# Splitting the conditioning projection's bias-and-ReLU (the fill of qT) between VectorE and ScalarE

A Trainium2 kernel in raw Bass, reviewed for correctness before it was run.

## The reference

~~~python
import numpy as np
import jax
import jax.numpy as jnp
def _softmax(x, axis=-1):
    return jax.nn.softmax(x, axis=axis)
def _gelu(x):
    return jax.nn.gelu(x, approximate=True)
def _silu(x):
    return jax.nn.silu(x)
def _sigmoid(x):
    return jax.nn.sigmoid(x)
def _layernorm(x, axis=-1, eps=1e-05):
    m = jnp.mean(x, axis=axis, keepdims=True)
    v = jnp.var(x, axis=axis, keepdims=True)
    return (x - m) / jnp.sqrt(v + eps)
def _scatter_add(tgt, idx, src, axis=0):
    return tgt.at[idx].add(src)
def _segment_sum(src, seg, n):
    return jax.ops.segment_sum(src, seg, n)
kernel_name = 'mk_adaln_ffn_d1_seqx_r8_f71a4a'
def setup_inputs(seed: int=0):
    np.random.seed(seed)
    _w = jnp.asarray
    def _rec_inputs():
        import jax
        import jax.numpy as jnp
        _rk = jax.random.key(seed)
        x = -8.015e-05 + 0.9999 * jax.random.normal(jax.random.fold_in(_rk, 1), (128, 32, 256), jnp.float32)
        _lenS = 32 - jax.random.randint(jax.random.fold_in(_rk, 7), (128,), 0, max(1, 32 // 4) + 1, jnp.int32)
        _lenS2 = 32 - jax.random.randint(jax.random.fold_in(_rk, 8), (128,), 0, max(1, 32 // 4) + 1, jnp.int32)
        cond_1024 = 0.00191187 + 0.999416 * jax.random.normal(jax.random.fold_in(_rk, 11), (128, 128), jnp.float32)
        return (x, cond_1024)
    x, cond_1024 = _rec_inputs()
    def _L0_cond_setup():
        import jax, jax.numpy as jnp
        import numpy as np
        B, N, V_DIM, Q_DIM = (32, 100, 256, 128)
        key = jax.random.key(seed)
        k1, k2, k3, k4 = jax.random.split(key, 4)
        v = jax.random.normal(k1, (B, N, V_DIM), dtype=jnp.float32)
        q = jax.random.normal(k2, (B, Q_DIM), dtype=jnp.float32)
        W3 = jax.random.normal(k3, (Q_DIM, V_DIM), dtype=jnp.float32) * (1.0 / np.sqrt(Q_DIM))
        b3 = jnp.zeros((V_DIM,), dtype=jnp.float32)
        W2 = jax.random.normal(k4, (V_DIM, V_DIM), dtype=jnp.float32) * (1.0 / np.sqrt(V_DIM))
        b2 = jnp.zeros((V_DIM,), dtype=jnp.float32)
        return {'v': v, 'q': q, 'W3': W3, 'b3': b3, 'W2': W2, 'b2': b2}
    _L0_cond_all = _L0_cond_setup()
    _L0_cond_in = {k: v for k, v in _L0_cond_all.items() if k in ('W3', 'b3', 'W2', 'b2')}
    del _L0_cond_all
    def _L0_ffn_setup():
        import jax, jax.numpy as jnp
        import numpy as np
        D_MODEL = 256
        HIDDEN = int(2 * D_MODEL * 4 / 3)
        def ternary_quant(w):
            s = jnp.mean(jnp.abs(w))
            q = jnp.clip(jnp.round(w / s), -1.0, 1.0) * s
            return w + jax.lax.stop_gradient(q - w)
        key = jax.random.key(seed)
        k0, k1, k2, k3 = jax.random.split(key, 4)
        x = jax.random.normal(k0, (4, 512, D_MODEL), dtype=jnp.float32)
        std_in = 1.0 / np.sqrt(D_MODEL)
        std_h = 1.0 / np.sqrt(HIDDEN)
        w1 = jax.random.uniform(k1, (HIDDEN, D_MODEL), jnp.float32, -std_in, std_in)
        w3 = jax.random.uniform(k2, (HIDDEN, D_MODEL), jnp.float32, -std_in, std_in)
        w2 = jax.random.uniform(k3, (D_MODEL, HIDDEN), jnp.float32, -std_h, std_h)
        return {'x': x, 'w1': w1, 'w3': w3, 'w2': w2}
    _L0_ffn_all = _L0_ffn_setup()
    _L0_ffn_in = {k: v for k, v in _L0_ffn_all.items() if k in ('w1', 'w3', 'w2')}
    del _L0_ffn_all
    return {'x': x, 'cond_1024': cond_1024, 'L0_cond_W3': _L0_cond_in['W3'], 'L0_cond_b3': _L0_cond_in['b3'], 'L0_cond_W2': _L0_cond_in['W2'], 'L0_cond_b2': _L0_cond_in['b2'], 'L0_ffn_w1': _L0_ffn_in['w1'], 'L0_ffn_w3': _L0_ffn_in['w3'], 'L0_ffn_w2': _L0_ffn_in['w2']}
def reference(x, cond_1024, L0_cond_W3, L0_cond_b3, L0_cond_W2, L0_cond_b2, L0_ffn_w1, L0_ffn_w3, L0_ffn_w2):
    import jax
    import jax.numpy as jnp
    def _L0_cond_ref(v, q, W3, b3, W2, b2):
        import jax, jax.numpy as jnp
        import numpy as np
        B, N, V_DIM, Q_DIM = (32, 100, 256, 128)
        q_emb = jax.nn.relu(q @ W3 + b3)
        n = v.shape[1]
        v_sum = jnp.sum(v, axis=1, keepdims=True)
        x = (n * v + v_sum) * q_emb[:, None, :]
        return jax.nn.relu(x @ W2 + b2)
    def _L0_ffn_ref(x, w1, w3, w2):
        import jax, jax.numpy as jnp
        import numpy as np
        D_MODEL = 256
        HIDDEN = int(2 * D_MODEL * 4 / 3)
        def ternary_quant(w):
            s = jnp.mean(jnp.abs(w))
            q = jnp.clip(jnp.round(w / s), -1.0, 1.0) * s
            return w + jax.lax.stop_gradient(q - w)
        w1q = ternary_quant(w1)
        w3q = ternary_quant(w3)
        w2q = ternary_quant(w2)
        h1 = jnp.einsum('bsd,hd->bsh', x, w1q)
        h3 = jnp.einsum('bsd,hd->bsh', x, w3q)
        g = jax.nn.silu(h1) * h3
        return jnp.einsum('bsh,dh->bsd', g, w2q)
    x = x + _L0_ffn_ref(_L0_cond_ref(x, cond_1024, L0_cond_W3, L0_cond_b3, L0_cond_W2, L0_cond_b2), L0_ffn_w1, L0_ffn_w3, L0_ffn_w2)
    return x
_drawn_inputs = setup_inputs
def setup_inputs(seed=0):
    import zlib
    import numpy as np
    out = dict(_drawn_inputs(seed))
    spreads = {'L0_cond_b3': (0.0, 0.1), 'L0_cond_b2': (0.0, 0.8)}
    factors = {}
    for name, (base, spread) in spreads.items():
        noise = np.random.default_rng([zlib.crc32(name.encode()), seed]).standard_normal(out[name].shape)
        drawn = base * np.exp(spread * noise) if base else spread * noise
        out[name] = jnp.asarray(drawn.astype(out[name].dtype))
    for name, factor in factors.items():
        out[name] = (out[name] * factor).astype(out[name].dtype)
    return out
~~~

## The kernel before

This version passed the check below.

~~~python
from contextlib import ExitStack
import concourse.bass as bass
from concourse import mybir
F32 = mybir.dt.float32
F32R = mybir.dt.float32r
BF16 = mybir.dt.bfloat16
ALU = mybir.AluOpType
ACT = mybir.ActivationFunctionType
AX = mybir.AxisListType
P = 128
WARM_UP = 5
BANK = 512
def adaln_ternary_ffn_kernel(nc, x, cond, W3, b3, W2, b2, w1, w3, w2, out):
    B, S, D = x.shape
    Q = cond.shape[1]
    H = w1.shape[0]
    DC = D // P
    HC = H // P
    HR = H - HC * P
    HR2 = 64
    RM = HR2 + HR
    W2_HALF = (HC + 1) // 2
    STEPS = HC + 1
    PARTS = [range(0, 2), range(2, STEPS)]
    LOADED = STEPS // 2
    GT = BANK
    NG = B * S // GT
    TT = GT // P
    HALVES = 2
    NH = NG * HALVES
    HT = GT // HALVES
    HB = HT // S
    HTT = TT // HALVES
    AHEAD = 2
    EARLY = AHEAD * HALVES
    SUMMED = (1, 2)
    NCT = 4
    SUM_AT = range(STEPS + 2, (NG - 1) * STEPS, STEPS)
    FIRST_OUT = 5
    TURNED = range(NG - 1)
    NC = 4
    BT = 32
    QB = P // BT
    HTB = HT // BT
    W_COUNT = float(H * D)
    assert B == P and Q == P and HR <= HR2 and RM <= P and NG == 8 and HT % S == 0 and DC == 2 and STEPS == 6 and EARLY == 4 and S == BT and len(SUM_AT) == NG - AHEAD
    x_v = x.rearrange("b s d -> (b s) d").rearrange("(g t p) d -> g p t d", t=TT, p=P)
    x_b = x.rearrange("b s d -> (b s) d").rearrange("(n b t) (c q e) -> n q t c b e", b=HTB, t=BT, c=DC, e=BT)
    out_b = out.rearrange("b s d -> (b s) d").rearrange("(g b t) (c q e) -> g q t c b e", b=GT // BT, t=BT, c=DC, e=BT)
    out_v = out.rearrange("b s d -> (b s) d").rearrange("(g t p) d -> g p t d", t=TT, p=P)
    with ExitStack() as ctx:
        def sb(name, shape, dt):
            return ctx.enter_context(nc.sbuf_tensor(name, shape, dt))
        def sem(name):
            return ctx.enter_context(nc.semaphore(name))
        cond_sb = sb("cond_sb", [P, Q], F32)
        b_rows = sb("b_rows", [2 * DC, P], F32)
        condT = sb("condT", [P, B], F32)
        b_cols = sb("b_cols", [P, 2 * DC], F32)
        b3_col = [b_cols[:, c:c + 1] for c in range(DC)]
        b2_col = [b_cols[:, DC + c:DC + c + 1] for c in range(DC)]
        W3_sb = sb("W3_sb", [P, D], F32)
        W2_sb = sb("W2_sb", [P, DC, D], F32)
        qT = sb("qT", [P, NH, DC, HB], F32)
        w1_sb = sb("w1_sb", [P, STEPS, D], F32)
        w3_sb = sb("w3_sb", [P, STEPS, D], F32)
        w2_sb = sb("w2_sb", [P, DC, H], F32)
        w1_t = sb("w1_t", [P, STEPS, D], BF16)
        w3_t = sb("w3_t", [P, STEPS, D], BF16)
        w2_t = sb("w2_t", [P, DC, H], BF16)
        abs_sums = sb("abs_sums", [P, 3, 2], F32)
        scales = sb("scales", [P, 3], F32)
        limits = sb("limits", [P, 3], F32)
        inverse = sb("inverse", [P, 3], F32)
        checked = sb("checked", [P, 3], F32)
        out_scale = sb("out_scale", [P, 1], F32)
        T13 = sb("T13", [P, DC, 2 * HC * P + 2 * HR2], F32R)
        T2 = sb("T2", [P, STEPS, D], F32R)
        ident = sb("ident", [P, P], F32)
        ident16 = sb("ident16", [P, P], BF16)
        ones = sb("ones", [P, P], F32)
        mix = sb("mix", [P, P], F32)
        warm = sb("warm", [P, 1], F32)
        xo = sb("xo", [P, AHEAD + 1, TT, D], F32)
        sizes = [sb(f"size{k}", [P, n], F32) for k, n in enumerate((STEPS * D, STEPS * D, DC * H))]
        xb = sb("xb", [P, NH, DC, HT], F32)
        turned = sb("turned", [P, 2, DC, GT], F32)
        xT = sb("xT", [P, 2, DC, HT], F32)
        vsum = sb("vsum", [P, 2, DC * HB], F32)
        y = sb("y", [P, 2, DC, HT], F32)
        x1 = sb("x1", [P, 2, DC, HT], F32)
        ct = sb("ct", [P, NCT, DC, HT], F32)
        c_hi = sb("c_hi", [P, NC, DC, GT], F32R)
        c_lo = sb("c_lo", [P, NC, DC, GT], F32R)
        silu = sb("silu", [P, 2, GT], F32)
        gf = sb("gf", [P, 3, GT], F32)
        g_hi = [sb(f"g_hi{j}", [P, GT], F32R) for j in range(HC)]
        g_lo = [sb(f"g_lo{j}", [P, GT], F32R) for j in range(HC)]
        g_rest = sb("g_rest", [P, GT], F32R)
        bank = ctx.enter_context(nc.psum_tensor("bank", [P, 8, BANK], F32))
        h1 = [bank[:, 2 * s, :] for s in range(2)]
        h3 = [bank[:, 2 * s + 1, :] for s in range(2)]
        o = [bank[:, 4 + b, :].rearrange("p (t d) -> p t d", t=2) for b in range(TT // 2)]
        o_turned = [bank[:, 4 + c, :] for c in range(DC)]
        o_last = bank[:, 6, 0:D]
        condT_ps = bank[:, 4, 0:B]
        b_cols_ps = bank[:, 3, 0:2 * DC]
        qT_ps = bank[:, 5, 0:DC * B].rearrange("p (c b) -> p c b", c=DC)
        sums_ps = [bank[:, b, 0:2] for b in (4, 5, 7)]
        w13_ps = [[bank[:, 2 + k + 2 * part, :].bitcast(BF16)[:, 0:DC * len(PARTS[part]) * P]
                   .rearrange("p (c n) -> p c n", c=DC) for part in range(2)] for k in range(2)]
        w2_ps = [bank[:, 4 + b, :].bitcast(BF16) for b in range(2)]
        def mixed_of(n):
            return bank[:, (6, 0, 2, 0)[n], :]
        def z_of(n):
            b = (7, 1, 7, 6)[n] if n < EARLY else (7, 6)[n % 2]
            return bank[:, b, :].rearrange("p (c n) -> p c n", c=DC)
        got_cond, got_W3, got_W2, got_b = sem("got_cond"), sem("got_W3"), sem("got_W2"), sem("got_b")
        got_w1, got_w3 = [[sem(f"got_w{k}_{part}") for part in range(2)] for k in (1, 3)]
        got_w2 = sem("got_w2")
        got_first = [sem(f"got_first{t}") for t in range(HTT)]
        got_half = [sem(f"got_half{n}") for n in range(1, EARLY)]
        got_blocks = [sem(f"got_blocks{n}") for n in range(NH)]
        got_group = sem("got_group")
        stored = sem("stored")
        turned_stored = [sem(f"turned_stored{s}") for s in range(2)]
        added = sem("added")
        const_ready = sem("const_ready")
        zeroed = sem("zeroed")
        mix_ready = sem("mix_ready")
        first_part_done = sem("first_part_done")
        condT_done, condT_copied = sem("condT_done"), sem("condT_copied")
        b_cols_done, b_cols_copied = sem("b_cols_done"), sem("b_cols_copied")
        q_done, q_ready = sem("q_done"), sem("q_ready")
        abs_done, sums_done, limit_done = sem("abs_done"), sem("sums_done"), sem("limit_done")
        scale_step = sem("scale_step")
        first_abs_done = sem("first_abs_done")
        ternary_done = [sem(f"ternary_done{k}") for k in range(3)]
        checked_done = sem("checked_done")
        first_hi_done, early_hi_done, early_lo_done = sem("first_hi_done"), sem("early_hi_done"), sem("early_lo_done")
        wT_done = sem("wT_done")
        part_done = [sem("w1_part_done"), sem("w3_part_done")]
        T1_copied, T3_copied, T2_copied = sem("T1_copied"), sem("T3_copied"), sem("T2_copied")
        mixed_done, xT_done, vsum_done, y_done, x1_done = sem("mixed_done"), sem("xT_done"), sem("vsum_done"), sem("y_done"), sem("x1_done")
        z_done, relu_done, c_hi_done, c_lo_done = sem("z_done"), sem("relu_done"), sem("c_hi_done"), sem("c_lo_done")
        h1_done, h3_done = sem("h1_done"), sem("h3_done")
        silu_done, g_done, g_hi_done, g_lo_done = sem("silu_done"), sem("g_done"), sem("g_hi_done"), sem("g_lo_done")
        o_done = [sem(f"o_done{b}") for b in range(2)]
        o_free = [sem(f"o_free{b}") for b in range(2)]
        block = ctx.enter_context(nc.Block())
        def by_batch(ap):
            return ap.rearrange("p (b s) -> p b s", s=S)
        def flat(ap):
            return ap.rearrange("p c n -> p (c n)")
        def over_sequence(ap):
            return ap.unsqueeze(2).broadcast_to([P, DC * HB, S])
        def half_of(tensor, n):
            return tensor[:, n // HALVES % NC, :, n % HALVES * HT:(n % HALVES + 1) * HT]
        def kept(g):
            return xo[:, min(g, AHEAD)]
        def rows_of(j):
            return slice(0, P) if j < HC else slice(0, HR)
        def summed_at(m):
            return (SUM_AT.index(m) + AHEAD) * HALVES if m in SUM_AT else None
        @block.sync
        def _(sp):
            for free in o_free:
                sp.sem_inc(free, 1)
            def load_half(n):
                g, h = n // HALVES, n % HALVES
                sp.dma_start(kept(g)[:, h * HTT:(h + 1) * HTT], x_v[g, :, h * HTT:(h + 1) * HTT]).then_inc(got_half[n - 1], 16)
            def load_w13(w_sb, w, got):
                cut = LOADED * P
                sp.dma_start(w_sb[:, 0:LOADED, :], w[0:cut, :].rearrange("(j p) d -> p j d", p=P)).then_inc(got[0], 16)
                sp.dma_start(w_sb[:, LOADED:HC, :], w[cut:HC * P, :].rearrange("(j p) d -> p j d", p=P)).then_inc(got[1], 16)
                sp.dma_start(w_sb[0:HR, HC, :], w[HC * P:H, :]).then_inc(got[1], 16)
            sp.dma_start(kept(0)[:, 0], x_v[0, :, 0]).then_inc(got_first[0], 16)
            sp.dma_start(W3_sb[:], W3).then_inc(got_W3, 16)
            sp.dma_start(kept(0)[:, 1], x_v[0, :, 1]).then_inc(got_first[1], 16)
            load_half(1)
            sp.dma_start(W2_sb[:], W2.rearrange("(c p) n -> p c n", p=P)).then_inc(got_W2, 16)
            load_half(2)
            sp.wait_ge(zeroed, 2)
            load_w13(w1_sb, w1, got_w1)
            load_half(3)
            load_w13(w3_sb, w3, got_w3)
            sp.dma_start(w2_sb[:], w2.rearrange("(c p) h -> p c h", p=P)).then_inc(got_w2, 16)
            def load_blocks(n):
                for q in range(QB):
                    sp.dma_start(xb[q * BT:(q + 1) * BT, n].rearrange("t c (b e) -> t c b e", e=BT), x_b[n, q]
                                 ).then_inc(got_blocks[n], 16)
            for n in [*range(EARLY, EARLY + 3 * HALVES), *range(EARLY), *range(EARLY + 3 * HALVES, NH)]:
                load_blocks(n)
            sp.dma_start(kept(NG - 1), x_v[NG - 1]).then_inc(got_group, 16)
            for g in TURNED:
                sp.wait_ge(added, DC * (g + 1))
                for q in range(QB):
                    sp.dma_start(out_b[g, q], turned[q * BT:(q + 1) * BT, g % 2].rearrange("t c (b e) -> t c b e", e=BT)
                                 ).then_inc(turned_stored[g % 2], 16)
            for b, t0, t1, n in ((0, 0, 2, 1), (1, 2, 3, 1), (1, 3, 4, 2)):
                sp.wait_ge(o_free[b], NG + n)
                sp.dma_start(out_v[NG - 1, :, t0:t1], kept(NG - 1)[:, t0:t1]).then_inc(stored, 16)
            sp.wait_ge(stored, 16 * (TT // 2 + 1))
            for s in range(2):
                sp.wait_ge(turned_stored[s], 16 * QB * len(TURNED[s::2]))
        @block.gpsimd
        def _(pool):
            nc.gpsimd.memset(ident[:], 0.0).then_inc(const_ready, 1)
            pool.wait_ge(const_ready, 1)
            nc.gpsimd.affine_select(out=ident[:], in_=ident[:], compare_op=ALU.not_equal, fill=1.0, base=0,
                                    pattern=[[-1, P]], channel_multiplier=1).then_inc(const_ready, 1)
            nc.gpsimd.memset(w1_sb[:, HC, :], 0.0).then_inc(zeroed, 1)
            nc.gpsimd.memset(w3_sb[:, HC, :], 0.0).then_inc(zeroed, 1)
            pool.wait_ge(const_ready, 2)
            nc.gpsimd.tensor_copy(ident16[:], ident[:]).then_inc(const_ready, 1)
            nc.gpsimd.memset(ones[:], 1.0).then_inc(const_ready, 1)
            nc.gpsimd.memset(T2[:, HC, :].bitcast(F32), 0.0).then_inc(zeroed, 1)
            nc.gpsimd.memset(g_rest[:].bitcast(F32), 0.0).then_inc(zeroed, 1)
            def scale_by_q(n):
                pool.wait_ge(y_done, n - EARLY + 1 + len(SUMMED))
                pool.wait_ge(z_done, n - 1)
                nc.gpsimd.tensor_tensor(by_batch(flat(x1[:, n % 2])), by_batch(flat(y[:, n % 2])),
                                        over_sequence(flat(qT[:, n])), ALU.mult).then_inc(x1_done, 1)
            def lo_of_c(n):
                pool.wait_ge(c_hi_done, n - EARLY + 1)
                nc.gpsimd.tensor_tensor(half_of(c_lo, n), ct[:, n % NCT], half_of(c_hi, n).bitcast(F32),
                                        ALU.subtract).then_inc(c_lo_done, 1)
            for n in range(HALVES):
                pool.wait_ge(relu_done, DC * (n + 1))
                nc.gpsimd.tensor_copy(half_of(c_hi, n), ct[:, n % NCT]).then_inc(first_hi_done, 1)
            pool.wait_ge(early_lo_done, 1)
            pool.wait_ge(x1_done, EARLY)
            for n in range(1, EARLY):
                if n < HALVES:
                    pool.wait_ge(first_hi_done, n + 1)
                else:
                    pool.wait_ge(early_hi_done, n - HALVES + 1)
                nc.gpsimd.tensor_tensor(half_of(c_lo, n), ct[:, n % NCT], half_of(c_hi, n).bitcast(F32),
                                        ALU.subtract).then_inc(early_lo_done, 1)
            def add_x(g):
                for c in range(DC):
                    pool.wait_ge(o_free[c], g + 2)
                    for h in range(HALVES):
                        pool.wait_ge(got_blocks[g * HALVES + h], 16 * QB)
                    there = turned[:, g % 2, c].rearrange("p (h n) -> p h n", h=HALVES)
                    nc.gpsimd.tensor_tensor(there, there, xb[:, g * HALVES:(g + 1) * HALVES, c], ALU.add).then_inc(added, 1)
            for n in range(EARLY, NH, HALVES):
                for i in range(HALVES):
                    scale_by_q(n + i)
                if n // HALVES > AHEAD:
                    add_x(n // HALVES - AHEAD)
                for i in range(HALVES):
                    lo_of_c(n + i)
            add_x(TURNED[-1])
        @block.scalar
        def _(act):
            act.dma_start(cond_sb[:], cond).then_inc(got_cond, 16)
            act.dma_start(b_rows[0:DC, :], b3.rearrange("(c p) -> c p", p=P)).then_inc(got_b, 16)
            act.dma_start(b_rows[DC:2 * DC, :], b2.rearrange("(c p) -> c p", p=P)).then_inc(got_b, 16)
            act.wait_ge(const_ready, 2)
            nc.scalar.activation(warm[:], ident[:, 0:1], ACT.Silu)
            act.wait_ge(condT_done, 1)
            nc.scalar.copy(condT[:], condT_ps).then_inc(condT_copied, 1)
            act.wait_ge(b_cols_copied, 1)
            def relu(n):
                act.wait_ge(z_done, n + 1)
                if n >= NCT + EARLY:
                    act.wait_ge(c_lo_done, n - NCT - EARLY + 1)
                elif n >= NCT:
                    act.wait_ge(early_lo_done, n - NCT + 1)
                for c in range(DC):
                    nc.scalar.activation(ct[:, n % NCT, c, :], z_of(n)[:, c, :], ACT.Relu, bias=b2_col[c]
                                         ).then_inc(relu_done, 1)
            def hi_of_c(n):
                act.wait_ge(relu_done, DC * (n + 1))
                nc.scalar.copy(half_of(c_hi, n), ct[:, n % NCT]).then_inc(c_hi_done, 1)
            def abs_sum(k, w_sb, part, got, count):
                act.wait_ge(got, count)
                flat_w = w_sb[:].rearrange("p a b -> p (a b)")
                half = LOADED * D if k < 2 else H
                cols = slice(part * half, (part + 1) * half)
                nc.scalar.activation(sizes[k][:, cols], flat_w[:, cols], ACT.Abs,
                                     accum_out=abs_sums[:, k, part:part + 1]).then_inc(abs_done, 1)
            def signs_of_T13(k, part, copied):
                act.wait_ge(part_done[k], part + 1)
                first, whole = PARTS[part][0], len(PARTS[part]) - part
                nc.scalar.activation(T13[:, :, (k * HC + first) * P:(k * HC + first + whole) * P],
                                     w13_ps[k][part][:, :, 0:whole * P], ACT.Sign).then_inc(copied, 1)
                if part:
                    rest = 2 * HC * P + k * HR2
                    nc.scalar.activation(T13[:, :, rest:rest + HR2], w13_ps[k][part][:, :, whole * P:whole * P + HR2],
                                         ACT.Sign).then_inc(copied, 1)
            def signs_of_T2():
                act.wait_ge(wT_done, 1)
                act.wait_ge(zeroed, 4)
                nc.scalar.activation(T2[:, 0:W2_HALF, :],
                                     w2_ps[0][:, 0:W2_HALF * D].rearrange("p (j d) -> p j d", d=D), ACT.Sign
                                     ).then_inc(T2_copied, 1)
            def signs_of_T2_end():
                nc.scalar.activation(T2[:, W2_HALF:HC, :],
                                     w2_ps[1][:, 0:(HC - W2_HALF) * D].rearrange("p (j d) -> p j d", d=D), ACT.Sign
                                     ).then_inc(T2_copied, 1)
                for row in (0, HR2):
                    nc.scalar.activation(T2[row:row + HR, HC, :],
                                         w2_ps[1][0:HR, (HC - W2_HALF) * D:(STEPS - W2_HALF) * D], ACT.Sign
                                         ).then_inc(T2_copied, 1)
            relu(0)
            abs_sum(0, w1_sb, 0, got_w1[0], 16)
            abs_sum(0, w1_sb, 1, got_w1[1], 32)
            relu(1)
            abs_sum(1, w3_sb, 0, got_w3[0], 16)
            abs_sum(1, w3_sb, 1, got_w3[1], 32)
            signs_of_T13(0, 0, T1_copied)
            relu(2)
            signs_of_T13(1, 0, T3_copied)
            abs_sum(2, w2_sb, 1, got_w2, 16)
            def silu_step(m):
                j = m % STEPS
                r = rows_of(j)
                act.wait_ge(h1_done, m + 1)
                if m >= 2:
                    act.wait_ge(g_done, m - 1)
                nc.scalar.activation(silu[r, m % 2, :], h1[j % 2][r], ACT.Silu, scale=checked[r, 0:1]
                                     ).then_inc(silu_done, 1)
            def hi_step(m):
                j = m % STEPS
                act.wait_ge(g_done, m + 1)
                hi = g_hi[j][:] if j < HC else g_rest[0:HR, :]
                nc.scalar.copy(hi, gf[rows_of(j), m % 3, :]).then_inc(g_hi_done, 1)
            act.wait_ge(checked_done, 1)
            silu_step(0)
            relu(3)
            signs_of_T13(0, 1, T1_copied)
            signs_of_T13(1, 1, T3_copied)
            for m in range(NG * STEPS):
                n = summed_at(m)
                if n is not None:
                    hi_step(m)
                    for i in range(HALVES):
                        relu(n + i)
                        hi_of_c(n + i)
                if m + 1 < NG * STEPS:
                    silu_step(m + 1)
                if n is None:
                    hi_step(m)
                if m == 1:
                    signs_of_T2()
                if m == 2:
                    signs_of_T2_end()
        @block.tensor
        def _(pe):
            def mix_x(n):
                if n:
                    pe.wait_ge(got_half[n - 1], 16)
                if n == 3:
                    pe.wait_ge(x1_done, 2)
                if n == 2:
                    pe.wait_ge(b_cols_done, 1)
                mixed = mixed_of(n)
                for t in range(HTT):
                    if n == 0 and t == 1:
                        transpose_b()
                        project_q()
                    if n == 0:
                        pe.wait_ge(got_first[t], 16)
                    for c in range(DC):
                        there = mixed[:, c * HT + t * P:c * HT + (t + 1) * P]
                        rows = kept(n // HALVES)[:, n % HALVES * HTT + t, c * P:(c + 1) * P]
                        if n in SUMMED:
                            last = pe.transpose(there, rows, ident[:])
                        else:
                            last = pe.matmul(there, rows, mix[:], start=True, stop=True)
                last.then_inc(mixed_done, 1)
            def project_q():
                pe.wait_ge(got_W3, 16)
                pe.wait_ge(condT_copied, 1)
                for c in range(DC):
                    pe.matmul(qT_ps[:, c, :], W3_sb[:, c * P:(c + 1) * P], condT[:], start=True, stop=True
                              ).then_inc(q_done, 1)
            def transpose_b():
                pe.wait_ge(got_b, 16 * 2)
                pe.transpose(b_cols_ps, b_rows[:], ident[0:2 * DC, 0:2 * DC]).then_inc(b_cols_done, 1)
            def project_by_parts(n):
                z = z_of(n)
                for k in range(DC):
                    if k:
                        pe.wait_ge(x1_done, n + 1)
                    else:
                        pe.wait_ge(first_part_done, n + 1)
                    for c in range(DC):
                        last = pe.matmul(z[:, c, :], W2_sb[:, k, c * P:(c + 1) * P], x1[:, n % 2, k, :],
                                         start=(k == 0 and c == 0), stop=(k == DC - 1), skip_group_check=True)
                last.then_inc(z_done, 1)
            def project_c(n):
                pe.wait_ge(x1_done, n + 1)
                if n >= EARLY:
                    pe.wait_ge(relu_done, DC * (n - n % HALVES))
                elif n == 2:
                    pe.wait_ge(relu_done, DC)
                z = z_of(n)
                for c in range(DC):
                    for k in range(DC):
                        last = pe.matmul(z[:, c, :], W2_sb[:, k, c * P:(c + 1) * P], x1[:, n % 2, k, :],
                                         start=(k == 0), stop=(k == DC - 1))
                last.then_inc(z_done, 1)
            def sum_partitions(k):
                if k == 2:
                    pe.wait_ge(first_abs_done, 1)
                pe.wait_ge(abs_done, (2, 4, 5)[k])
                pe.matmul(sums_ps[k], ones[:], abs_sums[:, k, :], start=True, stop=True).then_inc(sums_done, 1)
            def transpose_w13(k, part, w_t):
                pe.wait_ge(ternary_done[k], part + 1)
                for c in range(DC):
                    for i, j in enumerate(PARTS[part]):
                        last = pe.transpose(w13_ps[k][part][:, c, i * P:(i + 1) * P], w_t[:, j, c * P:(c + 1) * P],
                                            ident16[:])
                last.then_inc(part_done[k], 1)
            def transpose_w2():
                pe.wait_ge(ternary_done[2], 1)
                pe.wait_ge(T3_copied, 3)
                for j in range(STEPS):
                    rows = P if j < HC else HR
                    for c in range(DC):
                        col = (j % W2_HALF) * D + c * P
                        last = pe.transpose(w2_ps[j // W2_HALF][0:rows, col:col + P], w2_t[:, c, j * P:j * P + rows],
                                            ident16[:])
                last.then_inc(wT_done, 1)
            filler = nc.const_aps.tensor(1.0, [P, BANK], BF16)
            for _ in range(WARM_UP):
                pe.matmul(bank[:, 7, :], filler[:, 0:P], filler, start=True, stop=True)
            pe.wait_ge(const_ready, 2)
            pe.wait_ge(got_cond, 16)
            pe.transpose(condT_ps, cond_sb[:], ident[:]).then_inc(condT_done, 1)
            def keep_busy(n):
                for _ in range(n):
                    pe.matmul(bank[:, 7, 0:P], filler[:, 0:P], filler[:, 0:P], start=True, stop=True)
            keep_busy(2)
            pe.wait_ge(mix_ready, 6)
            mix_x(0)
            keep_busy(3)
            mix_x(1)
            pe.wait_ge(got_W2, 16)
            project_by_parts(0)
            mix_x(2)
            project_by_parts(1)
            mix_x(3)
            pe.wait_ge(const_ready, 4)
            sum_partitions(0)
            project_c(2)
            pe.wait_ge(x1_done, EARLY - 1)
            transpose_w13(0, 0, w1_t)
            pe.wait_ge(q_ready, DC)
            sum_partitions(1)
            project_c(3)
            transpose_w13(1, 0, w3_t)
            def hidden_product(m, dst, col, done):
                g, j = m // STEPS, m % STEPS
                w = P if j < HC else RM
                passes = [(k, part) for k in range(DC) for part in (c_hi, c_lo)]
                for i, (k, part) in enumerate(passes):
                    last = pe.matmul(dst[j % 2][0:w, :], T13[:, k, col:col + w], part[:, g % NC, k, :],
                                     start=(i == 0), stop=(i == len(passes) - 1))
                last.then_inc(done, 1)
            def h1_step(m):
                j = m % STEPS
                g = m // STEPS
                if j == 0 and g < AHEAD:
                    pe.wait_ge(early_lo_done, HALVES * (g + 1))
                elif j == 0:
                    pe.wait_ge(c_lo_done, HALVES * (g - AHEAD + 1))
                if m >= 2:
                    pe.wait_ge(g_done, m - 1)
                hidden_product(m, h1, (j if j < HC else 2 * HC) * P, h1_done)
            def h3_step(m):
                hidden_product(m, h3, (HC + m % STEPS) * P, h3_done)
            def output_share(m, b, tiles):
                g, j = m // STEPS, m % STEPS
                pe.wait_ge(g_lo_done, m + 1)
                parts = [(g_hi[j], P), (g_lo[j], P)] if j < HC else [(g_rest, RM)]
                if j == 0:
                    pe.wait_ge(o_free[b], g + 1)
                for i, (part, rows) in enumerate(parts):
                    for n, (t, out_ps) in enumerate(tiles.items()):
                        last = pe.matmul(out_ps, part[0:rows, t * P:(t + 1) * P], T2[0:rows, j, :],
                                         start=(j == 0 and i == 0 and n == 0), stop=(j == HC),
                                         skip_group_check=True)
                if j == HC:
                    last.then_inc(o_done[b], 1)
            def turned_step(m):
                g, j = m // STEPS, m % STEPS
                pe.wait_ge(g_lo_done, m + 1)
                parts = [(g_hi[j], P), (g_lo[j], P)] if j < HC else [(g_rest, RM)]
                if m == 0:
                    pe.wait_ge(T2_copied, 4)
                for c in range(DC):
                    if j == 0:
                        pe.wait_ge(o_free[c], g + 1)
                    for i, (part, rows) in enumerate(parts):
                        last = pe.matmul(o_turned[c], T2[0:rows, j, c * P:(c + 1) * P], part[0:rows, :],
                                         start=(j == 0 and i == 0), stop=(j == HC))
                    if j == HC:
                        last.then_inc(o_done[c], 1)
            def output_step(m):
                if m // STEPS in TURNED:
                    turned_step(m)
                    return
                for b in range(TT // 2):
                    output_share(m, b, {2 * b + t: o[b][:, t, :] for t in range(2)})
            pe.wait_ge(x1_done, EARLY)
            pe.wait_ge(T1_copied, 1)
            h1_step(0)
            pe.wait_ge(relu_done, DC * HALVES)
            pe.wait_ge(T3_copied, 1)
            h3_step(0)
            transpose_w13(0, 1, w1_t)
            h1_step(1)
            transpose_w13(1, 1, w3_t)
            pe.wait_ge(relu_done, DC * (EARLY - 1))
            sum_partitions(2)
            h3_step(1)
            LAST = (NG - 1) * STEPS
            for m in range(NG * STEPS):
                j = m % STEPS
                if m >= 2:
                    if m == 2:
                        pe.wait_ge(T1_copied, 3)
                    h1_step(m)
                    if m == 2:
                        pe.wait_ge(T3_copied, 3)
                    if j < HC:
                        h3_step(m)
                if m == 2:
                    transpose_w2()
                n = summed_at(m)
                if n is not None:
                    project_c(n)
                    project_c(n + 1)
                ready = m - 2
                if FIRST_OUT <= m < LAST + 2 and (ready % STEPS != 0 or n is not None):
                    if m == FIRST_OUT:
                        for late in range(ready):
                            output_step(late)
                    elif ready % STEPS == 1 and summed_at(m - 1) is None:
                        output_step(ready - 1)
                    output_step(ready)
            pe.wait_ge(relu_done, DC * NH)
            last_tiles = [(0, {0: o[0][:, 0, :], 1: o[0][:, 1, :]}), (1, {2: o[1][:, 0, :]}), (1, {3: o_last})]
            for j in range(STEPS - 3):
                for b, tiles in last_tiles:
                    output_share(LAST + j, b, tiles)
            for b, tiles in last_tiles:
                for j in range(STEPS - 3, STEPS):
                    output_share(LAST + j, b, tiles)
        @block.vector
        def _(dve):
            def scale_mixed(n):
                if n in SUMMED:
                    dve.wait_ge(y_done, nth_summed(n))
                else:
                    dve.wait_ge(mixed_done, n + 1)
                if n >= 2:
                    dve.wait_ge(z_done, n - 1)
                whole = flat(y[:, n % 2]) if n in SUMMED else mixed_of(n)
                nc.vector.tensor_tensor(by_batch(flat(x1[:, n % 2])), by_batch(whole),
                                        over_sequence(flat(qT[:, n])), ALU.mult).then_inc(x1_done, 1)
            def scale_by_parts(n):
                if n in SUMMED:
                    dve.wait_ge(y_done, nth_summed(n))
                else:
                    dve.wait_ge(mixed_done, n + 1)
                for k, done in enumerate((first_part_done, x1_done)):
                    whole = y[:, n % 2, k] if n in SUMMED else mixed_of(n)[:, k * HT:(k + 1) * HT]
                    nc.vector.tensor_tensor(by_batch(x1[:, n % 2, k]), by_batch(whole),
                                            qT[:, n, k].unsqueeze(2).broadcast_to([P, HB, S]), ALU.mult).then_inc(done, 1)
            def transpose_x(n):
                dve.wait_ge(got_blocks[n], 16 * QB)
                if n >= EARLY + 2:
                    dve.wait_ge(y_done, nth_summed(n - 2))
                nc.vector.transpose(flat(xT[:, n % 2]), flat(xb[:, n])).then_inc(xT_done, 1)
            def transposed(n):
                return mixed_of(n) if n in SUMMED else flat(xT[:, n % 2])
            def nth_summed(n):
                return SUMMED.index(n) + 1 if n in SUMMED else n - EARLY + 1 + len(SUMMED)
            def sum_sequence(n):
                if n in SUMMED:
                    dve.wait_ge(mixed_done, n + 1)
                else:
                    dve.wait_ge(xT_done, n - EARLY + 1)
                nc.vector.tensor_reduce(vsum[:, n % 2, :], by_batch(transposed(n)), AX.X, ALU.add).then_inc(vsum_done, 1)
            def add_sum(n):
                dve.wait_ge(vsum_done, nth_summed(n))
                if n >= EARLY:
                    dve.wait_ge(x1_done, max(n - 1, SUMMED[-1] + 1))
                nc.vector.scalar_tensor_tensor(
                    out=by_batch(flat(y[:, n % 2])), in0=by_batch(transposed(n)), scalar=float(S),
                    in1=over_sequence(vsum[:, n % 2, :]), op0=ALU.mult, op1=ALU.add).then_inc(y_done, 1)
            def early_lo(n):
                dve.wait_ge(first_hi_done, n + 1)
                nc.vector.tensor_tensor(half_of(c_lo, n), ct[:, n % NCT], half_of(c_hi, n).bitcast(F32),
                                        ALU.subtract).then_inc(early_lo_done, 1)
            def early_hi(n):
                dve.wait_ge(relu_done, DC * (n + 1))
                nc.vector.tensor_copy(half_of(c_hi, n), ct[:, n % NCT]).then_inc(early_hi_done, 1)
            def flat_weight(w):
                return w[:].rearrange("p a b -> p (a b)")
            def abs_sum(k, w_sb, n, got):
                dve.wait_ge(got, 16)
                nc.vector.scalar_tensor_tensor(out=sizes[k][:, 0:n], in0=flat_weight(w_sb)[:, 0:n], scalar=-1.0,
                                               in1=flat_weight(w_sb)[:, 0:n], op0=ALU.mult, op1=ALU.max,
                                               accum_out=abs_sums[:, k, 0:1]).then_inc(first_abs_done, 1)
            def limit(k):
                dve.wait_ge(sums_done, k + 1)
                nc.vector.tensor_scalar(limits[:, k:k + 1], sums_ps[k][:, 0:1], sums_ps[k][:, 1:2], 0.5 / W_COUNT,
                                        ALU.add, ALU.mult).then_inc(limit_done, 1)
            def above_limit(k, w_sb, w_t, cols):
                dve.wait_ge(limit_done, k + 1)
                nc.vector.scalar_tensor_tensor(out=flat_weight(w_t)[:, cols], in0=sizes[k][:, cols],
                                               scalar=limits[:, k:k + 1], in1=flat_weight(w_sb)[:, cols],
                                               op0=ALU.is_gt, op1=ALU.mult).then_inc(ternary_done[k], 1)
            def check_scales(cols, step):
                nc.vector.tensor_scalar(scales[:, cols], limits[:, cols], 2.0, None, ALU.mult).then_inc(scale_step, 1)
                dve.wait_ge(scale_step, step + 1)
                nc.vector.reciprocal(inverse[:, cols], scales[:, cols]).then_inc(scale_step, 1)
                dve.wait_ge(scale_step, step + 2)
                nc.vector.scalar_tensor_tensor(out=checked[:, cols], in0=inverse[:, cols], scalar=0.0,
                                               in1=scales[:, cols], op0=ALU.mult, op1=ALU.add
                                               ).then_inc(checked_done, 1)
            nc.vector.memset(mix[:], 0.0).then_inc(mix_ready, 1)
            dve.wait_ge(mix_ready, 1)
            for i in range(P // S):
                nc.vector.memset(mix[i * S:(i + 1) * S, i * S:(i + 1) * S], 1.0).then_inc(mix_ready, 1)
            dve.wait_ge(const_ready, 2)
            dve.wait_ge(mix_ready, 5)
            nc.vector.scalar_tensor_tensor(out=mix[:], in0=ident[:], scalar=float(S), in1=mix[:], op0=ALU.mult,
                                           op1=ALU.add).then_inc(mix_ready, 1)
            dve.wait_ge(b_cols_done, 1)
            nc.vector.tensor_copy(b_cols[:], b_cols_ps).then_inc(b_cols_copied, 1)
            dve.wait_ge(b_cols_copied, 1)
            dve.wait_ge(q_done, DC)
            for c in range(DC):
                nc.vector.tensor_scalar(qT[:, :, c, :], qT_ps[:, c, :].rearrange("p (h b) -> p h b", b=HB), b3_col[c], 0.0,
                                        ALU.add, ALU.max).then_inc(q_ready, 1)
            dve.wait_ge(q_ready, DC)
            parts = [slice(part[0] * D, (part[-1] + 1) * D) for part in PARTS]
            scale_by_parts(0)
            for n in SUMMED:
                sum_sequence(n)
                add_sum(n)
                if n < HALVES:
                    scale_by_parts(n)
                else:
                    scale_mixed(n)
            early_lo(0)
            limit(0)
            above_limit(0, w1_sb, w1_t, parts[0])
            scale_mixed(3)
            limit(1)
            above_limit(1, w3_sb, w3_t, parts[0])
            check_scales(slice(0, 1), 0)
            above_limit(0, w1_sb, w1_t, parts[1])
            above_limit(1, w3_sb, w3_t, parts[1])
            abs_sum(2, w2_sb, H, got_w2)
            early_hi(2)
            def g_step(m):
                g, j = m // STEPS, m % STEPS
                r = rows_of(j)
                dve.wait_ge(silu_done, m + 1)
                if m >= 3:
                    dve.wait_ge(g_lo_done, m - 2)
                if j < HC:
                    dve.wait_ge(h3_done, g * HC + j + 1)
                second = h3[j % 2] if j < HC else h1[j % 2][HR2:RM, :]
                if g == 0:
                    nc.vector.tensor_tensor(gf[r, m % 3, :], silu[r, m % 2, :], second, ALU.mult).then_inc(g_done, 1)
                else:
                    nc.vector.scalar_tensor_tensor(out=gf[r, m % 3, :], in0=second, scalar=out_scale[r], in1=silu[r, m % 2, :],
                                                   op0=ALU.mult, op1=ALU.mult).then_inc(g_done, 1)
            def lo_step(m):
                j = m % STEPS
                dve.wait_ge(g_hi_done, m + 1)
                hi = g_hi[j][:] if j < HC else g_rest[0:HR, :]
                lo = g_lo[j][:] if j < HC else g_rest[HR2:RM, :]
                nc.vector.tensor_tensor(lo, gf[rows_of(j), m % 3, :], hi.bitcast(F32), ALU.subtract
                                        ).then_inc(g_lo_done, 1)
            def residual(g, b, out_ps, t0, t1, done):
                dve.wait_ge(o_done[b], done)
                dve.wait_ge(got_group, 16)
                xg = kept(g)[:, t0:t1, :]
                nc.vector.tensor_tensor(xg, out_ps, xg, ALU.add).then_inc(o_free[b], 1)
            def scale_and_add_x(c):
                dve.wait_ge(o_free[c], 2)
                for n in range(HALVES):
                    dve.wait_ge(got_blocks[n], 16 * QB)
                there = turned[:, 0, c].rearrange("p (h n) -> p h n", h=HALVES)
                nc.vector.scalar_tensor_tensor(out=there, in0=there, scalar=out_scale[:, 0:1], in1=xb[:, 0:HALVES, c],
                                               op0=ALU.mult, op1=ALU.add).then_inc(added, 1)
            def turn(g, c):
                dve.wait_ge(o_done[c], g + 1)
                if g - 2 in TURNED:
                    dve.wait_ge(turned_stored[g % 2], 16 * QB * (g // 2))
                nc.vector.transpose(turned[:, g % 2, c], o_turned[c]).then_inc(o_free[c], 1)
            def due_in(steps, m):
                n = summed_at(m + steps)
                return n if n is not None and n > EARLY else EARLY if summed_at(m + steps - 1) == EARLY else None
            for m in range(NG * STEPS + 1):
                g, j = m // STEPS, m % STEPS
                if 0 < g < NG and j == 2:
                    for c in range(DC):
                        turn(g - 1, c)
                if m < NG * STEPS:
                    g_step(m)
                if m:
                    lo_step(m - 1)
                if m == 1:
                    early_hi(3)
                if m == 0:
                    limit(2)
                    above_limit(2, w2_sb, w2_t, slice(0, DC * H))
                if m == 5:
                    check_scales(slice(1, 3), 2)
                    dve.wait_ge(checked_done, 2)
                    nc.vector.tensor_tensor(out_scale[:], checked[:, 1:2], checked[:, 2:3], ALU.mult
                                            ).then_inc(scale_step, 1)
                    dve.wait_ge(scale_step, 5)
                if summed_at(m + 6) is not None:
                    transpose_x(summed_at(m + 6))
                n = due_in(6, m)
                if n is not None:
                    sum_sequence(n)
                n = due_in(5, m)
                if n is not None:
                    add_sum(n)
                n = due_in(4, m)
                if n is not None:
                    transpose_x(n + 1)
                n = due_in(3, m)
                if n is not None:
                    sum_sequence(n + 1)
                n = due_in(2, m)
                if n is not None:
                    add_sum(n + 1)
                if m == STEPS + 2:
                    for c in range(DC):
                        scale_and_add_x(c)
            residual(NG - 1, 0, o[0], 0, 2, NG)
            residual(NG - 1, 1, o[1][:, 0:1, :], 2, 3, NG)
            residual(NG - 1, 1, o_last.unsqueeze(1), 3, 4, NG + 1)
_INS = ["x", "cond_1024", "L0_cond_W3", "L0_cond_b3", "L0_cond_W2", "L0_cond_b2", "L0_ffn_w1", "L0_ffn_w3", "L0_ffn_w2"]
_OUTS = [((128, 32, 256), "float32")]
def kernel(**inputs):
    import numpy as _np
    import concourse.bacc as _bacc
    from concourse import mybir as _mybir
    from concourse.bass_utils import run_bass_kernel_spmd as _run
    nc = _bacc.Bacc("TRN2", target_bir_lowering=False, num_devices=1)
    arrays, args = {}, []
    for name in _INS:
        a = _np.ascontiguousarray(inputs[name])
        arrays[f"in_{name}_dram"] = a
        args.append(nc.dram_tensor(f"in_{name}_dram", a.shape, _mybir.dt.from_np(a.dtype), kind="ExternalInput").ap())
    for i, (shape, dtype) in enumerate(_OUTS):
        dt = _mybir.dt.from_np(_np.dtype(dtype))
        args.append(nc.dram_tensor(f"out_{i}_dram", shape, dt, kind="ExternalOutput").ap())
    adaln_ternary_ffn_kernel(nc, *args)
    r = _run(nc, [arrays], core_ids=[0])
    return r.results[0]["out_0_dram"]
~~~

## The change

The conditioning vector qT = relu(q @ W3 + b3) used to be evacuated from PSUM by VectorE for all 16 half-groups before the first scaling could begin. This version has VectorE produce only the first two half-groups, which the first two scalings need. ScalarE, otherwise waiting for the first projection, produces the other fourteen with a biased Relu activation. A new semaphore, `q_rest_ready`, tells VectorE and TensorE when the second share is written and the PSUM bank is free.

~~~diff
--- before.py
+++ after.py
@@ -40,8 +40,9 @@
     TURNED = range(NG - 1)
     NC = 4
     BT = 32
     QB = P // BT
+    QF = HALVES * HB
     HTB = HT // BT
     W_COUNT = float(H * D)
     assert B == P and Q == P and HR <= HR2 and RM <= P and NG == 8 and HT % S == 0 and DC == 2 and STEPS == 6 and EARLY == 4 and S == BT and len(SUM_AT) == NG - AHEAD
     x_v = x.rearrange("b s d -> (b s) d").rearrange("(g t p) d -> g p t d", t=TT, p=P)
@@ -130,9 +131,9 @@
         mix_ready = sem("mix_ready")
         first_part_done = sem("first_part_done")
         condT_done, condT_copied = sem("condT_done"), sem("condT_copied")
         b_cols_done, b_cols_copied = sem("b_cols_done"), sem("b_cols_copied")
-        q_done, q_ready = sem("q_done"), sem("q_ready")
+        q_done, q_ready, q_rest_ready = sem("q_done"), sem("q_ready"), sem("q_rest_ready")
         abs_done, sums_done, limit_done = sem("abs_done"), sem("sums_done"), sem("limit_done")
         scale_step = sem("scale_step")
         first_abs_done = sem("first_abs_done")
         ternary_done = [sem(f"ternary_done{k}") for k in range(3)]
@@ -261,8 +262,13 @@
             nc.scalar.activation(warm[:], ident[:, 0:1], ACT.Silu)
             act.wait_ge(condT_done, 1)
             nc.scalar.copy(condT[:], condT_ps).then_inc(condT_copied, 1)
             act.wait_ge(b_cols_copied, 1)
+            act.wait_ge(q_ready, DC)
+            act.wait_ge(q_done, DC)
+            for c in range(DC):
+                nc.scalar.activation(qT[:, HALVES:NH, c, :], qT_ps[:, c, QF:B].rearrange("p (h b) -> p h b", b=HB), ACT.Relu,
+                                     bias=b3_col[c]).then_inc(q_rest_ready, 1)
             def relu(n):
                 act.wait_ge(z_done, n + 1)
                 if n >= NCT + EARLY:
                     act.wait_ge(c_lo_done, n - NCT - EARLY + 1)
@@ -449,8 +455,9 @@
             project_c(2)
             pe.wait_ge(x1_done, EARLY - 1)
             transpose_w13(0, 0, w1_t)
             pe.wait_ge(q_ready, DC)
+            pe.wait_ge(q_rest_ready, DC)
             sum_partitions(1)
             project_c(3)
             transpose_w13(1, 0, w3_t)
             def hidden_product(m, dst, col, done):
@@ -553,8 +560,9 @@
                     output_share(LAST + j, b, tiles)
         @block.vector
         def _(dve):
             def scale_mixed(n):
+                dve.wait_ge(q_rest_ready, DC)
                 if n in SUMMED:
                     dve.wait_ge(y_done, nth_summed(n))
                 else:
                     dve.wait_ge(mixed_done, n + 1)
@@ -637,10 +645,10 @@
             nc.vector.tensor_copy(b_cols[:], b_cols_ps).then_inc(b_cols_copied, 1)
             dve.wait_ge(b_cols_copied, 1)
             dve.wait_ge(q_done, DC)
             for c in range(DC):
-                nc.vector.tensor_scalar(qT[:, :, c, :], qT_ps[:, c, :].rearrange("p (h b) -> p h b", b=HB), b3_col[c], 0.0,
-                                        ALU.add, ALU.max).then_inc(q_ready, 1)
+                nc.vector.tensor_scalar(qT[:, 0:HALVES, c, :], qT_ps[:, c, 0:QF].rearrange("p (h b) -> p h b", b=HB), b3_col[c],
+                                        0.0, ALU.add, ALU.max).then_inc(q_ready, 1)
             dve.wait_ge(q_ready, DC)
             parts = [slice(part[0] * D, (part[-1] + 1) * D) for part in PARTS]
             scale_by_parts(0)
             for n in SUMMED:
~~~

## The check

The check is the build for the chip, then a run in the instruction-level simulator with its race detector on. The run must end, and the outputs must be finite and agree with the reference within bounds. The ways it can end:

A. it passes
B. a data race: two accesses to the same memory (SBUF, PSUM or DRAM) that nothing orders, a PSUM bank conflict among them
C. a semaphore race: a wait that different increments can meet, or an increment or clear that is not ordered with a wait and can change what the wait sees
D. deadlock or hang: instructions wait on each other for ever, whether the build finds the cycle, the simulator stops, or the run times out
E. NaN or inf turns up in an output or on the way
F. wrong values: finite, but they differ from the reference by more than the check allows
G. a read of memory that was never written or still holds another tile's data, or an access out of bounds
H. the build refuses the kernel: no space, an operand or instruction that the hardware rules do not allow, or a check of the builder such as low-precision accumulation
I. the chip stops the program with an error

## The review, before the run

**Sizes.** B=128, S=32, HT=256, so HB=8, NH=16, HALVES=2 and `QF = HALVES * HB` = 16. VectorE writes `qT[:, 0:HALVES, c, :]`, which is [128, 2, 8], from columns 0:16. ScalarE writes `qT[:, HALVES:NH, c, :]`, which is [128, 14, 8], from columns 16:128, and 112 = 14·8. The two shares are disjoint and cover all of qT. Column h·8+b still maps to half h, batch b. `QF` is defined after HALVES and HB.

**PSUM bank 5, the riskiest place.** PE writes it in `project_q` (`q_done` reaches 2). VectorE then reads it, and ScalarE reads it after that. Two engines reading one bank at once is a collision even without a write.
- VectorE against ScalarE: `act.wait_ge(q_ready, DC)` makes ScalarE wait for both VectorE reads to complete. `act.wait_ge(q_done, DC)` covers the PE writes directly.
- Next writer: `sum_partitions(1)`, since `sums_ps[1]` is bank 5. PE waits for both `q_ready` and `pe.wait_ge(q_rest_ready, DC)` first.
- Earlier PE writes after `project_q`: mixed_of uses banks 6, 0, 2, 0, z_of uses 7, 1, 7, 6, fillers use 7, `sum_partitions(0)` uses 4, and `transpose_w13(0, 0)` uses 2. None is bank 5.
- `limit(1)` on VectorE reads bank 5 only after `sums_done` 2, hence after the ScalarE reads. Later uses (w13_ps[1][1], w2_ps, o) follow in PE order.

**qT readers.**
- `scale_by_parts(0)` and `scale_by_parts(1)` read halves 0 and 1, which VectorE wrote itself and waited for with `dve.wait_ge(q_ready, DC)`.
- `scale_mixed(2)` and `scale_mixed(3)` read halves written by ScalarE, and each starts with `dve.wait_ge(q_rest_ready, DC)`.
- `scale_by_q(n)` on GpSimd reads halves 4 to 15 with no direct wait on the new semaphore. This place deserves the least trust. For n=4 it waits for `y_done` ≥ 4−4+1+2 = 3. Increments 1 and 2 come from SUMMED, and the third comes from `add_sum(4)`. VectorE issues that after `scale_mixed(2)`, which waited for `q_rest_ready`. The chain ScalarE → VectorE → GpSimd is closed, and larger n wait for later increments.

**Counts.** `q_ready` receives two increments, both from VectorE. `q_rest_ready` receives two, both from ScalarE in one loop. Every wait is for DC = 2, the final total, so no other increment can satisfy it early. Repeating the wait in `scale_mixed` is harmless. One more semaphore leaves the total well below 256, the count on the core, of which some are reserved.

**Deadlock.** ScalarE now stalls on `q_ready` before `relu(0)`. What VectorE needs first is const_ready (GpSimd), b_cols_done (PE) and q_done (PE). PE needs `condT_copied`, which ScalarE issues before the new wait. `transpose_b` and `project_q` run inside `mix_x(0)`, before anything PE needs from relu. PE's new wait stands after `x1_done` ≥ 3, and VectorE's stands in `scale_mixed(2)`. `q_rest_ready` depends on neither of them. No cycle appears.

**Operands and initial data.** `b3_col[c]` is read on ScalarE after the existing `act.wait_ge(b_cols_copied, 1)`. All 256 columns of qT_ps are written before `q_done` is 2. The activation reads fp32 PSUM, writes fp32 SBUF and takes a [P,1] bias, the same form as `relu(n)`. Both 3-D patterns have equal shape. qT is written once, so no write-after-read arises.

**Numerics.** The Trainium skill's "ScalarE: Activation LUTs" states that ACTIVATE computes func(scale·in + bias) with fp32 internals, and places relu in the 1-ULP budget and in every table set. relu(in + b3) therefore matches the old add-then-max within the check's bounds. No low-precision path is added.

Chances: A 94%, B 2.5%, C 0.5%, D 1%, E 0.3%, F 0.5%, G 0.4%, H 0.6%, I 0.2%.

Forecast: A.

## The result

The version passed the check. It also gave the right result on a Trainium2 chip.

## An earlier try

An earlier version of this change failed with a data race:

~~~text
PsumBankConflict: PSUM bank conflict (core 0): Activation READ(bank) and the earlier DVE READ(bank) both use PSUM bank 5, partitions 0-31, and nothing orders them: the earlier instruction is DVE instruction #9 and engine Activation is only synchronized with DVE instructions through #7. Two engines may not access one 2048-byte PSUM bank within the same 32-partition quadrant at the same time, reads included and whether or not their bytes overlap (here partitions 0-127 on DVE and 0-127 on Activation): the bank is one single-ported RAM per partition and the hardware does not arbitrate. On trn2 the NEFF runs to completion and NRT reports TRAINIUM_NC_ERROR_TYPE_PSUM_COLLISION (NRT_EXEC_COMPLETED_WITH_ERR, code 1004), a colliding read can return corrupted data and a colliding Activation or DVE write is mostly dropped; measured for every pairing of a PE write, an Activation read or write and a DVE read or write in one block, clean across quadrants and across banks. Order the two with a semaphore wait, or put them on different banks. (neuron-cc's scheduler fences such pairs, in a pass concourse does not run; Tile serializes the accesses to each PSUM bank.)
[cut]
~~~

From that version to this one:

~~~diff
--- before.py
+++ after.py
@@ -263,6 +263,7 @@
             act.wait_ge(condT_done, 1)
             nc.scalar.copy(condT[:], condT_ps).then_inc(condT_copied, 1)
             act.wait_ge(b_cols_copied, 1)
+            act.wait_ge(q_ready, DC)
             act.wait_ge(q_done, DC)
             for c in range(DC):
                 nc.scalar.activation(qT[:, HALVES:NH, c, :], qT_ps[:, c, QF:B].rearrange("p (h b) -> p h b", b=HB), ACT.Relu,
~~~

## Which parts matter

Each of these was run through the same check:

- the change without its part at lines 265 to 265 (from `def relu(n):`) of the kernel before: deadlocked ("DeadlockException: Deadlock detected! / simulate(): machine quiescent with 11 timeline(s) still parked — deadlock: /   core 0 I-135: parked on SemWait { wait: SyncWait { sync_type: semaphore, id: 134, ant_name: Some("added"), wait_mode: sem_ge_imm, wait_value: Some(2), wait_reg: None }, receive_overhead_ns: 0 }")
- the change without its part at lines 641 to 642 (from `nc.vector.tensor_scalar(qT[:, :, c, :], qT_ps[:, c, :].rearrange("p (h`) of the kernel before: passed the check

## Why

The decided place is PSUM bank 5, where `qT_ps` lies. PE writes it in `project_q`. VectorE then reads columns 0:16 and ScalarE reads 16:128, both over all 128 partitions. The columns are disjoint, but the bank and the quadrants are the same.

What orders the two readers is `act.wait_ge(q_ready, DC)`. VectorE increments `q_ready` once per `c`, so 2 means that both of its reads are complete. The earlier try differs from this version by that line only, and it failed with `PsumBankConflict`: Activation READ against DVE READ on bank 5. Its other wait, `act.wait_ge(q_done, DC)`, orders ScalarE after PE. VectorE waits for the same `q_done`, so both readers could start on one event.

The instruction numbers fit a count that starts at one and leaves out waits. One memset, four block memsets (P // S = 4) and the `mix` update make six; the `b_cols` copy is #7; the two `tensor_scalar` trips are #8 and #9. So `act.wait_ge(b_cols_copied, 1)` covers up to #7, and the c = 1 read, #9, was free of ScalarE. The Trainium skill's PSUM page says the same of silicon: reads against reads on one bank and quadrant collide.

The next writer of bank 5 is `sum_partitions(1)`. The line `pe.wait_ge(q_rest_ready, DC)` holds it until ScalarE has read. PE has by then also waited for `x1_done` 3. That third increment comes from `scale_mixed(2)`, behind VectorE's own `q_rest_ready` wait, so by the code PE's new wait looks doubly covered. Leaving it out was not run.

For `qT` in SBUF, halves 0 and 1 are VectorE's own writes, behind `dve.wait_ge(q_ready, DC)`. Halves 2 and 3 are read in `scale_mixed`, which starts with `dve.wait_ge(q_rest_ready, DC)`. GpSimd reads halves 4 to 15 in `scale_by_q`. Earlier in its stream stands `pool.wait_ge(x1_done, EARLY)`, which is met only after both `scale_mixed` calls. Dropping the `scale_mixed` wait would leave the read of half 2 unordered with ScalarE's writes. Half 3 is by the code covered a second time: `limit(0)` stands before `scale_mixed(3)` and waits for `sums_done`, which PE raises after ScalarE's two `abs_sum(0, ...)` calls, and these follow the `qT` activations in ScalarE's stream. Dropping the wait was not run.

Without the ScalarE block the kernel deadlocks. On VectorE the order is `scale_by_parts(0)`, `scale_by_parts(1)`, `scale_mixed(2)`, and much later `scale_and_add_x`. VectorE stops in `scale_mixed(2)`, since nothing increments `q_rest_ready`. SP reaches its store loop and waits for `added` ≥ 2, the g = 0 trip (DC · 1), which `scale_and_add_x` would have raised. The printed `added` wait is therefore downstream of the cause. PE, by the code, stops earlier than its new wait, at `x1_done` ≥ 3 in `project_c(2)`. The other ten parked timelines are not printed.

Without the narrowing on VectorE the version passes. VectorE then writes all 16 halves and ScalarE rewrites 2 to 15. The same `q_ready` wait orders the two writes, and VectorE's reads of halves 2 and 3 follow `q_rest_ready`. The narrowing is thus not needed for correctness.

On numerics, ReLU of `in + b3` replaces an add followed by a max with zero. The pass and the chip run show agreement within the bounds, not equal bits.

The evidence does not settle whether the change saves time, nor whether `act.wait_ge(q_done, DC)` is still needed. By the code VectorE's wait for the same value already implies it; not run.

## On a chip

A simulator pass alone would leave open whether ScalarE's table-driven ReLU and the hand-off of bank 5 hold on silicon; the reported right result on a Trainium2 chip answers this for that run. The skill's PSUM page says colliding reads can return wrong data near the edge of the overlap even without the error, so the safety of the hand-off rests on the `q_ready` wait in the code. No timing on the chip is shown.

## The review in hindsight

The review was right, and the deciding step was to ask what separates VectorE's and ScalarE's reads of bank 5, not only what separates each from PE. It wrote that "Two engines reading one bank at once is a collision even without a write" and closed the place with `act.wait_ge(q_ready, DC)`. That is exactly the line whose absence made the earlier try fail.

It gave its least trust to GpSimd's reads of `qT`, and its chain through `y_done` ≥ 3 is correct. A shorter proof was in the code: `pool.wait_ge(x1_done, EARLY)` stands before every `scale_by_q`. The place where the earlier try actually broke was the one it called riskiest at the top.

One small gap is that "well below 256" was stated without a count. The kernel declares 83 semaphores, so the conclusion stands.

## What to carry to other kernels

When work on one PSUM bank is split between VectorE and ScalarE within the same quadrants, order the two readers against each other; waiting for the matmul in both is not enough, and disjoint columns do not help. Then check that the bank's next writer waits for the new last reader. When a change adds a semaphore, pair each wait with the code that raises it: with the producer gone, the one parked wait printed from the deadlock report was on a different semaphore far downstream.
